# A change to a kernel

A Trainium2 kernel in raw Bass for eight cores. Each change is traced through the code before it is run; then its result is given, and at the end why.

## The inputs

From the reference program:

~~~python
kernel_name = 'mk_seq_preln_d1_jaxref_1024_7fe36c'
def setup_inputs(seed: int = 0):
    np.random.seed(seed)
    _w = jnp.asarray
    def _L0_attn_setup():
        import jax, jax.numpy as jnp
        import numpy as np
        C_EXP = 8.0
        key = jax.random.key(seed)
        k1, k2, k3, k4 = jax.random.split(key, 4)
        B, T, D = (8, 4096, 1024)
        x = jax.random.normal(k1, (B, T, D), dtype=jnp.float32)
        W_r = jax.random.normal(k2, (D, D), dtype=jnp.float32) * (1.0 / np.sqrt(D))
        W_i = jax.random.normal(k3, (D, D), dtype=jnp.float32) * (1.0 / np.sqrt(D))
        lambd = jax.random.normal(k4, (D,), dtype=jnp.float32)
        return {'x': x, 'W_r': W_r, 'W_i': W_i, 'lambd': lambd}
    _L0_attn_in = _L0_attn_setup()
    def _L0_ffn_setup():
        import jax, jax.numpy as jnp
        import numpy as np
        EPS = 1e-06
        LN_EPS = 1e-05
        def _absmean_core(W):
            gamma = jnp.mean(jnp.abs(W)) + EPS
            Ws = W / gamma
            Wq = jnp.sign(Ws) * jnp.minimum(jnp.round(jnp.abs(Ws)), 1.0)
            return (Wq, gamma)
        @jax.custom_vjp
        def absmean(W):
            return _absmean_core(W)[0]
        def _absmean_fwd(W):
            Wq, gamma = _absmean_core(W)
            return (Wq, gamma)
        def _absmean_bwd(gamma, g):
            return (g / gamma,)
        absmean.defvjp(_absmean_fwd, _absmean_bwd)
        def layernorm(x, w, b, eps=LN_EPS):
            mu = jnp.mean(x, axis=-1, keepdims=True)
            var = jnp.mean((x - mu) ** 2, axis=-1, keepdims=True)
            return (x - mu) * jax.lax.rsqrt(var + eps) * w + b
        key = jax.random.key(seed)
        k1, k2, k3 = jax.random.split(key, 3)
        d, h = (1024, 4096)
        B, T = (8, 2048)
        return {'x': jax.random.normal(k1, (B, T, d), jnp.float32), 'W_fc': jax.random.normal(k2, (h, d), jnp.float32), 'ln_w': jnp.ones((h,), jnp.float32), 'ln_b': jnp.zeros((h,), jnp.float32), 'W_proj': jax.random.normal(k3, (d, h), jnp.float32)}
    _L0_ffn_in = _L0_ffn_setup()
    _d = {
        "L0_attn_x": _L0_attn_in["x"],
        "L0_attn_W_r": _L0_attn_in["W_r"],
        "L0_attn_W_i": _L0_attn_in["W_i"],
        "L0_attn_lambd": _L0_attn_in["lambd"],
        "L0_ffn_W_fc": _L0_ffn_in["W_fc"],
        "L0_ffn_ln_w": _L0_ffn_in["ln_w"],
        "L0_ffn_ln_b": _L0_ffn_in["ln_b"],
        "L0_ffn_W_proj": _L0_ffn_in["W_proj"],
    }
    _x0 = _d["L0_attn_x"]
    _d["L0_attn_x"] = jax.random.normal(jax.random.fold_in(jax.random.key(seed), 1), (16, 2048, 1024), dtype=_x0.dtype)
    del _x0
    return _d
~~~

## The kernel

This version passes the check below. Parts that the changes do not touch are left out, as marked.

~~~python
import numpy as np
from contextlib import ExitStack
import concourse.bass as bass
import concourse.mybir as mybir
from concourse.bass_utils import run_bass_kernel_spmd
F32 = mybir.dt.float32
BF16 = mybir.dt.bfloat16
FP8 = mybir.dt.float8e4
I8 = mybir.dt.int8
AF = mybir.ActivationFunctionType
ALU = mybir.AluOpType
AXX = mybir.AxisListType.X
D = 1024
ND = 8
H = 4096
NH = 32
T = 512
NSUP = 8
EPS = 1e-5
QEPS = 1e-6
FC_PLACE = ("F0 G0 Q0 P0 F1 P1 P2 X0 F2 P3 X1 G1 F3 P4 X2 P5 "
            "F4 G2 P6 P7 F5 X3 L0 G3 F6 L1 R0 G4 F7 G5 G6 G7").split()
ABS_DVE = (3, 4, 5, 6, 7, 8, 9, 10, 11, 14, 16, 23, 27, 31)
def fc_steps():
    steps, loaded, summed, asked = [], 0, 0, {}
    free = set()
    def load(h):
        nonlocal loaded
        while loaded < NH and loaded % 8 in free:
            free.discard(loaded % 8)
            asked[loaded] = h
            loaded += 1
    nxt = 0
    for h in range(-1, NH):
        quant, sums = [], []
        upto = 4 if h < 0 else min(NH, 4 + -(-3 * (h + 1) // 2))
        while nxt < upto:
            quant.append(nxt)
            if FC_PLACE[nxt][0] == "P":
                free.add(int(FC_PLACE[nxt][1]))
                load(max(h, 0))
            nxt += 1
        todo = 0 if h < 0 or h == 20 else NH if h == 30 else 2
        while todo and summed in asked and asked[summed] + (1 if h == 30 else 4) <= h:
            n = summed
            on_dve = n % 3 != 2 if n < 9 else n % 4 == 3 and h < 22
            sums.append((n, "vector" if on_dve else "scalar"))
            free.add(n % 8)
            summed += 1
            load(h)
            todo -= 1
        steps.append((quant, sums))
    assert summed == NH and nxt == NH
    return steps
STEPS = fc_steps()
WP_SUMS = [s for _, sums in STEPS for s in sums]
def wp_of(n):
    return 8 + n if n < 24 else n - 24
def reload_slots():
    rot = [f"P{s}" for s in range(2, 8)] + ["A0", "A1", "Q0"]
    turn = {"A0": -3, "A1": -2, "Q0": -1}
    had = {f"P{s}": s for s in range(8)}
    slot, before = {}, {}
    for i in range(8, NH):
        z = min((z for z in rot if z[0] != "P" or 4 * int(z[1]) > i), key=lambda z: turn.get(z, int(z[1])))
        slot[i], before[i] = z, had.get(z)
        turn[z], had[z] = 100 + i, i
    return slot, before
RELOAD, RELOAD_BEFORE = reload_slots()
QB_ORDER = (3, 0, 1, 2)
def n_qa_fc(h):
    return h // 4 + 1 if h % 4 == 3 else h - h // 4 + 1
def n_qa_wp(i):
    return 8 + i // 4 + 1 if i % 4 == 3 else 24 + i - i // 4 + 1
def n_qb_wp(i):
    return NH + 4 * (i // 4) + QB_ORDER.index(i % 4) + 1
def n_abs_fc(h):
    return sum((j in ABS_DVE) == (h in ABS_DVE) for j in range(h + 1))
def n_abs_wp(n):
    eng = WP_SUMS[n][1]
    first = len(ABS_DVE) if eng == "vector" else NH - len(ABS_DVE)
    return first + sum(e == eng for _, e in WP_SUMS[:n + 1])
def n_st(k, which, c):
    return 8 * which + c + 1 if k == 0 else 16 + which * 4 + c // 2 + 1
def n_prep(k, which, c):
    return (2 * k + which) * 8 + c + 1
def n_add(k, c):
    return 7 * (k - 2) + max(c, 1)
def n_ln1(k, c):
    return (1, 2, 3, 3, 4, 4, 5, 5)[c] if k == 0 else 5 + (k - 1) * 8 + c + 1
def n_ln2(k, c):
    return c // 2 + 1 if k == 0 else 4 + (k - 1) * 8 + c + 1
def build_nc():
    nc = bass.Bass("TRN2", target_bir_lowering=False, detect_race_conditions=True)
    es = ExitStack()
    Xd = nc.dram_tensor("x", [NSUP, 128, ND * T], F32, kind="ExternalInput")
    WR = nc.dram_tensor("wr", [ND, 128, D], F32, kind="ExternalInput")
    WI = nc.dram_tensor("wi", [ND, 128, D], F32, kind="ExternalInput")
    WFC = nc.dram_tensor("wfc", [NH, 128, D], F32, kind="ExternalInput")
    WP = nc.dram_tensor("wp", [NH, 128, D], F32, kind="ExternalInput")
    LAM = nc.dram_tensor("lam", [128, ND], F32, kind="ExternalInput")
    LNW = nc.dram_tensor("lnw", [128, NH], F32, kind="ExternalInput")
    LNB = nc.dram_tensor("lnb", [128, NH], F32, kind="ExternalInput")
    Yd = nc.dram_tensor("y", [NSUP, 128, ND * T], F32, kind="ExternalOutput")
    sb = lambda name, shape, dt: es.enter_context(nc.sbuf_tensor(name, shape, dt))
    wr_q = sb("wr_q", [128, ND * D], BF16)
    wi_q = sb("wi_q", [128, ND * D], BF16)
    wfc_f = sb("wfc_f", [128, 8 * D], F32)
    wp_f = sb("wp_f", [128, 8 * D], F32)
    g_f = sb("g_f", [128, 8 * D], F32)
    xb = [sb("xb0", [128, ND * T], F32), sb("xb1", [128, ND * T], F32)]
    ln_f = [sb("ln0", [128, 2 * D], F32), sb("ln1", [128, 2 * D], F32)]
    t_a = sb("t_a", [128, 2 * T], F32)
    t_q = sb("t_q", [128, 2 * T], F32)
    rs_t = sb("rs_t", [128, T], F32)
    mb_t = sb("mb_t", [128, T], F32)
    r3_t = sb("r3_t", [128, 2 * T], F32)
    stx = sb("stx", [128, 2 * T], BF16)
    stq = sb("stq", [128, 2 * T], BF16)
# ... lines 120 to 132 left out
    acc = sb("acc", [128, 2 * NH], F32)
    thr = sb("thr", [128, 4], F32)
    cst = sb("cst", [128, 3], F32)
    gp = es.enter_context(nc.psum_tensor("gp", [128, 4 * T], F32))
    yp = es.enter_context(nc.psum_tensor("yp", [128, 2 * T], F32))
    pY = [yp[:, 0:T], yp[:, T:2 * T]]
    pS = es.enter_context(nc.psum_tensor("pS", [128, T], F32))
    pQ = es.enter_context(nc.psum_tensor("pQ", [128, T], F32))
# ... lines 141 to 147 left out
    stx_8 = stx[:, :].bitcast(I8)
    qi_place = [qi[:, 0:D], qi[:, D:2 * D], stx_8[:, 0:D], stx_8[:, D:2 * D]]
    ch = lambda buf, c: buf[:, c * T:(c + 1) * T]
    bank = lambda b: gp[:, b * T:(b + 1) * T]
    two = lambda ap: ap.rearrange("p (a t) -> p a t", a=2)
    both = lambda r: r[:, :].unsqueeze(1).to_broadcast([128, 2, T])
    regions = {"F": wfc_f, "P": wp_f, "G": g_f, "X": xb[1], "A": ln_f[0], "L": ln_f[1], "Q": gsq_f, "R": r3_t}
    def place(name):
        n = int(name[1])
        return regions[name[0]][:, n * D:(n + 1) * D]
    sem = lambda name: es.enter_context(nc.semaphore(name))
    d_x = [[sem(f"d_x{k}{c}") for c in range(ND)] for k in range(2)]
    d_lam, d_lnw, d_lnb = sem("d_lam"), sem("d_lnw"), sem("d_lnb")
    d_wr = [sem(f"d_wr{e}") for e in range(ND)]
    d_wi = [sem(f"d_wi{e}") for e in range(ND)]
    d_pl = {z: sem("d_" + z) for z in FC_PLACE}
    d_re = {z: sem("d_r" + z) for z in dict.fromkeys(RELOAD.values())}
    d_y = [sem(f"d_y{d}") for d in range(ND)]
    p_st, p_st3 = sem("p_st"), sem("p_st3")
    p_bc = [None, sem("p_bc1"), sem("p_bc2"), sem("p_bc3")]
    p_gate, p_fc, p_y, p_tot, p_cw = sem("p_gate"), sem("p_fc"), sem("p_y"), sem("p_tot"), sem("p_cw")
    a_step, a_clam, a_sq = sem("a_step"), sem("a_clam"), sem("a_sq")
    a_s = [None, sem("a_s1"), sem("a_s2")]
    a_hi = [None, sem("a_hi1"), sem("a_hi2")]
    a_so = [None, sem("a_so1"), sem("a_so2"), sem("a_so3")]
    a_m2 = [None, sem("a_m21"), sem("a_m22"), sem("a_m23")]
    a_mb = [None, sem("a_mb1"), sem("a_mb2"), sem("a_mb3")]
    a_rs = [None, sem("a_rs1"), sem("a_rs2"), sem("a_rs3")]
    a_gr, a_a, a_a2, a_l3, a_e5 = sem("a_gr"), sem("a_a"), sem("a_a2"), sem("a_l3"), sem("a_e5")
    a_gelu, a_gs, a_abs, a_qa = sem("a_gelu"), sem("a_gs"), sem("a_abs"), sem("a_qa")
    v_step, v_one, v_lnwb, v_cp = sem("v_step"), sem("v_one"), sem("v_lnwb"), sem("v_cp")
    v_var = [None, sem("v_var1"), sem("v_var2"), sem("v_var3")]
    v_mix = [None, sem("v_mix1"), sem("v_mix2"), sem("v_mix3")]
    v_ln1, v_ln2 = sem("v_ln1"), sem("v_ln2")
    v_sx = [None, sem("v_sx1"), sem("v_sx2")]
    v_ss = [None, sem("v_ss1"), sem("v_ss2")]
    v_lo = [None, sem("v_lo1"), sem("v_lo2")]
    v_q, v_qm, v_scan, v_x1 = sem("v_q"), sem("v_qm"), sem("v_scan"), sem("v_x1")
    v_gs, v_sc, v_ev0, v_ev = sem("v_gs"), sem("v_sc"), sem("v_ev0"), sem("v_ev")
    v_abs, v_inv, v_qa, v_qb, v_cwo, v_cw = (sem("v_abs"), sem("v_inv"), sem("v_qa"), sem("v_qb"),
                                             sem("v_cwo"), sem("v_cw"))
    sum_x = [None, ch(t_a, 0), rs_t[:, :]]
    sum_s = [None, ch(t_a, 1), mb_t[:, :]]
    sq_at = [None, [ch(t_q, 0), ch(t_q, 1)], [stx[:, :].bitcast(F32), stq[:, :].bitcast(F32)]]
    def x_landed(E, k, c):
        if k < 2:
            E.wait_ge(d_x[k][c & ~1], 16)
        else:
            E.wait_ge(d_x[k % 2][c], 16 * (k // 2 + (c % 2 == 0)))
    def abs_done(E, h):
        E.wait_ge(v_abs if h in ABS_DVE else a_abs, n_abs_fc(h))
    def qa_fc_done(E, h):
        E.wait_ge(v_qa if h % 4 == 3 else a_qa, n_qa_fc(h))
    def qa_wp_done(E, i):
        E.wait_ge(v_qa if i % 4 == 3 else a_qa, n_qa_wp(i))
    def wp_abs_done(E, n):
        E.wait_ge(v_abs if WP_SUMS[n][1] == "vector" else a_abs, n_abs_wp(n))
    wp_landed_value = lambda n: 32 + 16 * (n // 8)
    CW_AT = {3: (0, 1), 5: (1, 4)}
    of_s = lambda k, which: 2.0 if k < 2 else 1.0
    of_q = lambda k, which: 16 if k < 2 else 1
    halves = lambda row: row[:, :].bitcast(BF16)
    late = lambda k: 8 if k == 0 else 0
    def half_norms(h0):
        left, out = 2 * ND, {}
        for h in range(h0, NH - 1):
            out[h] = -(-left // (NH - 1 - h))
            left -= out[h]
        assert left == 0
        return out
    def sync(E):
        for c in range(0, ND, 2):
            E.dma_start(xb[0][:, c * T:(c + 2) * T], Xd[0, :, c * T:(c + 2) * T]).then_inc(d_x[0][c], 16)
        E.dma_start(lam_pp[:, :], LAM[:, :]).then_inc(d_lam, 16)
        E.dma_start(lnw_pp[:, :], LNW[:, :]).then_inc(d_lnw, 16)
        E.dma_start(lnb_pp[:, :], LNB[:, :]).then_inc(d_lnb, 16)
        E.wait_ge(d_wi[1], 16)
        for h in range(NH):
            E.dma_start(place(FC_PLACE[h]), WFC[h, :, :]).then_inc(d_pl[FC_PLACE[h]], 16)
        loaded, free = 0, set()
        def wp_load(n):
            E.dma_start(place(f"P{n % 8}"), WP[wp_of(n), :, :]).then_inc(d_pl[f"P{n % 8}"], 16)
        for quant, sums in STEPS:
            for h in quant:
                z = FC_PLACE[h]
                if z[0] == "X":
                    c = 2 * int(z[1])
                    qa_fc_done(E, h)
                    E.dma_start(xb[1][:, c * T:(c + 2) * T], Xd[1, :, c * T:(c + 2) * T]).then_inc(d_x[1][c], 16)
                if z[0] == "P":
                    free.add(int(z[1]))
                    while loaded < 8 and loaded in free:
                        qa_fc_done(E, FC_PLACE.index(f"P{loaded}"))
                        wp_load(loaded)
                        loaded += 1
            for n, _ in sums:
                if n < 24:
                    wp_abs_done(E, n)
                    wp_load(n + 8)
        for k in range(NSUP):
# ... lines 248 to 256 left out
    def gpsimd(E):
# ... lines 258 to 261 left out
        for i in range(8, NH):
            z = RELOAD[i]
            if RELOAD_BEFORE[i] is not None:
                qa_wp_done(E, RELOAD_BEFORE[i])
            elif z == "Q0":
                E.wait_ge(p_st3, 8)
            else:
                E.wait_ge(p_fc, NH)
            E.dma_start(place(z), WP[i, :, :]).then_inc(d_re[z], 16)
    def tensor(E):
        def gates_mm(k, e):
            q = e % 2
            for half, wq in ((0, wr_q), (1, wi_q)):
# ... lines 275 to 281 left out
                for d in range(ND):
                    if e == 0 and half == 0:
                        E.wait_ge(v_ln1, n_ln1(k, d))
                    m = E.matmul(bank(b), wq[:, e * D + d * 128:e * D + (d + 1) * 128], ch(ln[k % 2], d),
                                 start=(d == 0), stop=(d == ND - 1))
                    if half == 1 and d == ND - 1:
                        m.then_inc(p_gate, 1)
        def fc_group(k, h):
            b = h % 4
            if k == 0:
                E.wait_ge(v_qb, h + 1)
            if h >= 4:
                E.wait_ge(a_gelu, k * NH + h - 3)
# ... lines 295 to 303 left out
        def stat_pair(k, which, c, buf):
            E.wait_ge(a_sq, n_prep(k, which, c + 1))
            for first, src in ((0, stx), (64, stq)):
                for j in range(2):
                    m, one = ch(src, j), ones_bf
                    if first == 0:
                        m, one = ch(xb[k % 2], c + j), ones_f
                    mm = E.matmul(buf[first + 32 * j:first + 32 * j + 32, :], one[:, 0:32], m,
                                  start=(c == 0), stop=(c == ND - 2))
                    if first and j:
                        mm.then_inc(p_st, 1)
        def stat_full(c):
            E.wait_ge(a_sq, n_prep(0, 1, c))
            E.matmul(pS[:, :], ones_f[:, :], ch(xb[0], c), start=(c == 0), stop=(c == ND - 1))
            E.matmul(pQ[:, :], ones_bf[:, :], ch(stq, c % 2), start=(c == 0), stop=(c == ND - 1)).then_inc(p_st, 1)
        def spread(n, src, bS, bQ):
            parts = ch(halves(src), 1)
            E.matmul(bS[:, :], ones_bf[0:64, :], parts[0:64, :], start=True, stop=True)
            E.matmul(bQ[:, :], ones_bf[64:128, :], parts[64:128, :], start=True, stop=True).then_inc(p_bc[n], 1)
        def gather(k, which, bS, bQ):
            for b, src, n in ((bS, stx, 1), (bQ, stq, 2)):
                E.wait_ge(a_hi[which], 2 * (k - 2) + n)
                E.wait_ge(v_lo[which], 2 * (k - 2) + n)
                for j in range(2):
                    m = E.matmul(b[:, :], ones_bf[:, :], ch(src, j), start=(j == 0), stop=(j == 1))
            m.then_inc(p_bc[which], 1)
        def stat3(k, b):
# ... lines 331 to 336 left out
            for n in (0, 2):
                for first, src in ((0, lambda j: ch(g_sb, 4 * b + j)), (64, lambda j: ch(gsq, j))):
                    for j in (n, n + 1):
                        at = first + 32 * (j - n)
                        m = E.matmul(pS[at:at + 32, :], ones_bf[:, 0:32], src(j),
                                     start=(b == 0 and j < 2), stop=(b == NH // 4 - 1 and j >= 2))
                        if first and j == 3:
                            m.then_inc(p_st3, 1)
        def total(n):
            E.matmul(pY[0][:, 0:NH], ones_f[:, :], acc[:, n * NH:(n + 1) * NH], start=True, stop=True).then_inc(p_tot, 1)
        def feed(k):
            for h in range(NH):
                fc_group(k, h)
                if h >= 4 and h % 4 == 0:
                    stat3(k, h // 4 - 1)
                if k == 0 and h == 30:
                    for eng in ("scalar", "vector"):
                        wp_abs_done(E, max(n for n, s in enumerate(WP_SUMS) if s[1] == eng))
                    E.wait_ge(a_mb[1], 2)
                    total(1)
                n = h - late(k)
                if k == 0:
                    if n in (2, 4, 6, 8):
                        if n == 2:
                            E.wait_ge(v_inv, 1)
                        stat_pair(1, 0, n - 2, pY[0])
                    if n == 9:
                        E.wait_ge(v_mix[1], 1)
                        spread(1, rs_t, pY[0], pY[1])
                elif k + 1 < NSUP and n == 9:
                    E.wait_ge(v_ev0, k * ND)
                    gather(k + 1, 1, pY[0], pY[1])
        def y_part(k, d, kh0, kh1):
            b = d % 2
            if kh0 == 0:
# ... lines 372 to 381 left out
                if k == 0:
                    E.wait_ge(v_qb, NH + 4 * d + 4)
            for kh in range(kh0, kh1):
                if d == 0:
# ... lines 386 to 390 left out
        def half(k, n):
            y_part(k, n // 2, n % 2 * 16, n % 2 * 16 + 16)
        def cw_mm(d0, d1):
            if d0 == 0:
                E.wait_ge(v_var[3], 1)
                E.wait_ge(v_lnwb, 2)
            else:
                E.wait_ge(v_cwo, 1 if d0 == 1 else 2)
            for d in range(d0, d1):
                E.wait_ge(v_qb, NH + 4 * d + 4)
                for kh in range(NH):
                    m = E.matmul(pQ[:, 4 * d:4 * d + 4], wp_q[:, (d * NH + kh) * 128:(d * NH + kh + 1) * 128],
                                 lnwb[:, 4 * kh:4 * kh + 4], start=(kh == 0), stop=(kh == NH - 1))
            m.then_inc(p_cw, 1)
        def spread3(k):
            E.wait_ge(v_mix[3], k + 1)
            E.wait_ge(v_var[2], k + 1)
            spread(3, rs3_t, pS, pQ)
# ... lines 409 to 424 left out
        for k in range(1, NSUP):
            for e in range(ND):
# ... lines 427 to 433 left out
                else:
                    half(k - 1, e - 1 if k > 1 else e - 2)
                    if k == 1 and e in CW_AT:
                        cw_mm(*CW_AT[e])
                if k == 1 and e in (4, 6):
                    if e == 4:
                        E.wait_ge(a_mb[3], k)
# ... lines 441 to 472 left out
    def scalar(E):
        steps = 0
        def stepped():
            E.wait_ge(a_step, steps)
        def prep(k, which, c):
            sl = c % 2
            if which == 0:
                x_landed(E, k, c)
            else:
                E.wait_ge(v_x1, k * ND + c + 1)
            if k or which or c >= 2:
                before = (k, which, c - 2) if c >= 2 else (k, 0, ND - 2 + sl) if which else (k - 1, 1, ND - 2 + sl)
                E.wait_ge(p_st, n_st(*before))
            E.activation(ch(stq, sl), ch(xb[k % 2], c), AF.Square).then_inc(a_sq, 1)
        def square(k, which, c):
            if which == 1:
                if c == 0:
                    E.wait_ge(v_x1, k * ND)
                x_landed(E, k, c)
            else:
                E.wait_ge(v_x1, k * ND + c + 1)
                if c == 0:
                    E.wait_ge(p_bc[1], k)
            if c >= 2:
                E.wait_ge(v_ss[which], n_add(k, c - 2))
            E.activation(sq_at[which][c % 2], ch(xb[k % 2], c), AF.Square).then_inc(a_s[which], 1)
        def rounded_sums(k, which):
            E.wait_ge(v_sx[which], n_add(k, 7))
            if which == 2:
                E.wait_ge(v_ss[2], n_add(k, 6))
            else:
                E.wait_ge(p_bc[2], k - 1)
            E.activation(ch(stx, 0), sum_x[which], AF.Copy).then_inc(a_hi[which], 1)
            E.wait_ge(v_ss[which], n_add(k, 7))
            E.activation(ch(stq, 0), sum_s[which], AF.Copy).then_inc(a_hi[which], 1)
        def sums_out(n, buf, dst):
            E.activation(ch(halves(dst), 0), buf[:, :], AF.Copy).then_inc(a_so[n], 1)
        def row_mean(n, bS, size, RS, MB, of):
            E.activation(RS[:, :], bS[:, :], AF.Square, scale=of / size).then_inc(a_m2[n], 1)
            E.activation(MB[:, :], bS[:, :], AF.Copy, scale=-of / size).then_inc(a_mb[n], 1)
        def row_rs(n, count, RS):
            nonlocal steps
            E.wait_ge(v_var[n], count)
            E.activation(RS[:, :], RS[:, :], AF.Ln, bias=cst[:, 0:1]).then_inc(a_step, 1)
            steps += 1
            stepped()
            E.activation(RS[:, :], RS[:, :], AF.Exp, scale=-0.5).then_inc(a_rs[n], 1)
        def table_for(func):
            E.activation(cst[:, 1:2], cst[:, 0:1], func)
        def act_1(k, e):
            nonlocal steps
            pair = gp[:, 2 * (e % 2) * T:(2 * (e % 2) + 2) * T]
            E.wait_ge(p_gate, k * ND + e + 1)
            E.activation(pair, pair, AF.Exp, scale=-1.0).then_inc(a_step, 1)
            steps += 1
            return steps
        def act_2(k, e, first):
            nonlocal steps
# ... lines 531 to 545 left out
        def e5(k, e):
            E.wait_ge(v_qm, k * ND + e + 1)
            E.activation(ch(t_q, e % 2), ch(t_q, e % 2), AF.Exp).then_inc(a_e5, 1)
        def l3(k, e):
            if k:
                E.wait_ge(a_a2, (k - 1) * ND + e + 1)
                E.activation(ch(t_q, e % 2), ch(t_q, e % 2), AF.Ln, scale=-1.0, bias=1.0).then_inc(a_l3, 1)
            else:
                E.wait_ge(v_q, e + 1)
                E.activation(ch(t_q, e % 2), ch(t_q, e % 2), AF.Ln, bias=1.0).then_inc(a_l3, 1)
        def gate_step(k, e, mid):
            first = act_1(k, e)
            mid()
            if e:
                e5(k, e - 1)
            act_2(k, e, first)
            if e >= 2:
                second_sums(k, e - 2)
            l3(k, e)
        def second_sums(k, c):
            if k < 2:
                prep(k, 1, c)
            else:
                square(k, 2, c)
        def gate_tail(k):
            e5(k, 7)
            second_sums(k, 6)
            second_sums(k, 7)
        absn = 0
        def sum_abs(src, col, junk):
            nonlocal absn
            E.activation(junk, src, AF.Abs, accum_out=acc[:, col:col + 1]).then_inc(a_abs, 1)
            absn += 1
        def fc_abs(h, junk):
            E.wait_ge(d_pl[FC_PLACE[h]], 16)
            if junk is None:
                if absn:
                    E.wait_ge(a_abs, absn)
                sum_abs(place(FC_PLACE[h]), h, yp[:, :])
            else:
                E.wait_ge(a_abs, absn - 1)
                sum_abs(place(FC_PLACE[h]), h, junk)
        def scaled(src, sl, col, before):
            if before > 0:
                E.wait_ge(v_qb, before)
            E.activation(qi_place[sl], src, AF.Copy, scale=thr[:, col + 1:col + 2]).then_inc(a_qa, 1)
        def fc_scaled(h):
            E.wait_ge(d_pl[FC_PLACE[h]], 16)
            scaled(place(FC_PLACE[h]), h % 4, 0, h - 3)
        def wp_scaled(i):
            if i < 8:
                E.wait_ge(d_pl[f"P{i}"], 80)
                src = place(f"P{i}")
            else:
                z = RELOAD[i]
                E.wait_ge(d_re[z], 16 * sum(RELOAD[j] == z for j in range(8, i + 1)))
                src = place(z)
            scaled(src, i % 4, 2, n_qb_wp(i - 4) if i >= 4 else 28 + i + 1)
        def wp_step(n):
            for i in range(4 * n, 4 * n + 3):
                wp_scaled(i)
        junked = []
        def wp_abs(n):
            s, i = n % 8, wp_of(n)
            E.wait_ge(d_pl[f"P{s}"], wp_landed_value(n))
            if i >= 8:
                sum_abs(place(f"P{s}"), NH + i, place(f"P{s}"))
            else:
                if len(junked) >= 2:
                    E.wait_ge(a_abs, junked[-2])
                sum_abs(place(f"P{s}"), NH + i, (t_a, t_q)[len(junked) % 2][:, :])
                junked.append(absn)
        def feed(k):
            table_for(AF.Gelu)
            if k and k + 1 < NSUP:
                for c in range(2):
                    square(k + 1, 1, c)
            for h in range(NH):
                if k == 0:
                    quant, sums = STEPS[h + 1]
                    for j in quant:
                        if j % 4 != 3:
                            fc_scaled(j)
                    if h % 4 == 0:
                        qa_fc_done(E, FC_PLACE.index(f"G{h // 4}"))
                    for n, eng in sums:
                        if eng == "scalar":
                            wp_abs(n)
                E.wait_ge(p_fc, k * NH + h + 1)
                if h == 0 and k:
                    E.wait_ge(p_y, k * ND)
                E.activation(ch(g_sb, h), bank(h % 4), AF.Gelu).then_inc(a_gelu, 1)
                if k and h % 2:
                    E.wait_ge(a_gelu, k * NH + h + 1)
                    E.wait_ge(p_st3, (k * NH + h) // 4)
                    E.activation(ch(gsq, h % 4), ch(g_sb, h), AF.Square).then_inc(a_gs, 1)
                n = h - late(k)
                if k + 1 < NSUP:
                    if k == 0 and 0 <= n < ND:
                        prep(1, 0, n)
                    if k and 2 <= n < ND:
                        square(k + 1, 1, n)
                    if n == 8:
                        if k == 0:
                            E.wait_ge(p_st, n_st(1, 0, 6))
                            E.wait_ge(v_ln2, n_ln2(k, 7))
                            sums_out(1, pY[0], rs_t)
                        else:
                            rounded_sums(k + 1, 1)
                    if n == 10:
                        E.wait_ge(p_bc[1], k + 1)
                        E.wait_ge(v_ln2, n_ln2(k, 7))
                        row_mean(1, pY[0], D, rs_t, mb_t, of_s(k + 1, 1))
                    if n == 11:
                        row_rs(1, k + 2, rs_t)
        E.wait_ge(d_lam, 16)
        E.wait_ge(v_one, 1)
        E.activation(lnmc[:, :], lam_pp[:, :], AF.Exp, scale=-1.0).then_inc(a_step, 1)
        steps += 1
        stepped()
        E.activation(lnmc[:, :], lnmc[:, :], AF.Ln, bias=1.0).then_inc(a_step, 1)
        steps += 1
        stepped()
        E.activation(lnmc[:, :], lnmc[:, :], AF.Ln, scale=8.0).then_inc(a_clam, 1)
        for c in range(ND):
            prep(0, 0, c)
        E.wait_ge(a_clam, 1)
        E.wait_ge(p_st, n_st(0, 0, 7))
        row_mean(1, pY[0], D, rs_t, mb_t, 1.0)
        row_rs(1, 1, rs_t)
        E.wait_ge(a_mb[1], 1)
        E.wait_ge(v_var[1], 1)
        for h in range(3):
            fc_abs(h, None)
        for e in range(ND):
            gate_step(0, e, lambda: None)
        e5(0, 7)
        prep(0, 1, 6)
        for h in (12, 13):
            fc_abs(h, None)
        prep(0, 1, 7)
        E.wait_ge(p_st, n_st(0, 1, 7))
        E.wait_ge(v_ln1, n_ln1(0, 7))
        row_mean(2, pS, D, rs_t, mb_t, 32.0)
        fc_abs(15, None)
        row_rs(2, 1, rs_t)
        fc_abs(17, None)
        E.wait_ge(v_x1, ND)
        for h in (*range(18, 23), *range(24, 27), *range(28, 31)):
            fc_abs(h, (t_q, t_a)[absn % 2][:, :])
        E.wait_ge(a_abs, absn)
        E.wait_ge(v_inv, 1)
        for j in STEPS[0][0]:
            if j % 4 != 3:
                fc_scaled(j)
        feed(0)
        E.wait_ge(v_inv, 2)
        wp_step(0)
        for k in range(1, NSUP):
            def mid(e):
                if e == 0:
                    E.wait_ge(p_st3, k * 8)
                    if k == 1:
                        qa_fc_done(E, FC_PLACE.index("R0"))
                    else:
                        E.wait_ge(v_ev, (k - 1) * ND)
                    sums_out(3, pS, rs3_t)
                if e == 1:
                    E.wait_ge(p_bc[3], k)
                    row_mean(3, pS, H, rs3_t, rm3_t, 1.0 / 16)
                    row_rs(3, k, rs3_t)
                if k == 1 and e < 7:
                    wp_step(e + 1)
            if k == 1:
                E.wait_ge(a_abs, absn)
            table_for(AF.Exp)
            for e in range(ND):
                gate_step(k, e, lambda: mid(e))
            gate_tail(k)
            if k == 1:
                E.wait_ge(p_st, n_st(k, 1, 6))
                E.wait_ge(v_ln1, n_ln1(k, 7))
                sums_out(2, pS, rs_t)
            else:
                rounded_sums(k, 2)
            E.wait_ge(p_bc[2], k)
            row_mean(2, pS, D, rs_t, mb_t, of_s(k, 2))
            row_rs(2, k + 1, rs_t)
            if k == 1:
                E.wait_ge(v_qb, 2 * NH)
            feed(k)
        table_for(AF.Exp)
        E.wait_ge(p_st3, NSUP * 8)
        E.wait_ge(v_ev, (NSUP - 1) * ND)
        sums_out(3, pS, rs3_t)
        E.wait_ge(p_bc[3], NSUP)
        row_mean(3, pS, H, rs3_t, rm3_t, 1.0 / 16)
        row_rs(3, NSUP, rs3_t)
    def vector(E):
        steps = 0
        slots = 0
        def stepped():
            E.wait_ge(v_step, steps)
        def step(ins):
            nonlocal steps
            ins.then_inc(v_step, 1)
            steps += 1
        def tmp_slot():
            nonlocal slots
            slots += 1
            return ch(tmp, slots % 2)
        def variance(n, count, bQ, size, RS):
            E.wait_ge(a_m2[n], count)
            E.scalar_tensor_tensor(RS[:, :], bQ[:, :], 1.0 / size, RS[:, :], ALU.mult, ALU.subtract).then_inc(v_var[n], 1)
        def add_x(k, which, c):
            src = xb[k % 2]
            if which == 1:
                if c == 1:
# ... lines 764 to 770 left out
            if c > 1:
                E.wait_ge(v_sx[which], n_add(k, c - 1))
            E.tensor_tensor(sum_x[which], ch(src, 0) if c == 1 else sum_x[which], ch(src, c), ALU.add
                            ).then_inc(v_sx[which], 1)
        def add_s(k, which, c):
            E.wait_ge(a_s[which], (k - 2) * ND + c + 1)
            if c > 1:
                E.wait_ge(v_ss[which], n_add(k, c - 1))
            E.tensor_tensor(sum_s[which], sq_at[which][0] if c == 1 else sum_s[which], sq_at[which][c % 2], ALU.add
                            ).then_inc(v_ss[which], 1)
        def remainder(k, which, n):
            E.wait_ge(a_hi[which], 2 * (k - 2) + n + 1)
            full, at = ((sum_x, stx), (sum_s, stq))[n]
            E.tensor_tensor(ch(at, 1), full[which], ch(at, 0), ALU.subtract).then_inc(v_lo[which], 1)
        def mixed(n, count, buf, dst):
            E.wait_ge(a_so[n], count)
            E.scalar_tensor_tensor(ch(halves(dst), 1), ch(halves(dst), 0), cst[:, 2:3], buf[:, :], ALU.mult, ALU.add
                                   ).then_inc(v_mix[n], 1)
        def row_mb(n, count, RS, MB):
            E.wait_ge(a_rs[n], count)
            E.wait_ge(a_mb[n], count)
            step(E.tensor_tensor(MB[:, :], MB[:, :], RS[:, :], ALU.mult))
            stepped()
        def norm_first(k, c):
            tt = tmp_slot()
            step(E.tensor_tensor(tt, ch(xb[k % 2], c), rs_t[:, :], ALU.mult))
            return tt, steps
        def norm_second(k, c, tt, at, done):
            E.wait_ge(v_step, at)
            E.tensor_tensor(ch(ln[k % 2], c), tt, mb_t[:, :], ALU.add).then_inc(done, 1)
        def norm(k, c, done):
            norm_second(k, c, *norm_first(k, c), done)
        def norm_pair(k, c, done, count):
            src, out = xb[k % 2][:, c * T:(c + 2) * T], ln[k % 2][:, c * T:(c + 2) * T]
            if count:
                E.wait_ge(done, count)
            step(E.tensor_tensor(two(tmp[:, :]), two(src), both(rs_t), ALU.mult))
            stepped()
            E.tensor_tensor(two(out), two(tmp[:, :]), both(mb_t), ALU.add).then_inc(done, 1)
        def g_q(e):
            q = e % 2
            E.wait_ge(a_a, e + 1)
            if e >= 2:
                E.wait_ge(v_x1, e - 1)
            E.scalar_tensor_tensor(ch(t_q, q), ch(t_a, q), -1.0, ch(t_a, q), ALU.mult, ALU.mult).then_inc(v_q, 1)
        def g_qm(k, e):
            q = e % 2
            E.wait_ge(a_l3, k * ND + e + 1)
            E.scalar_tensor_tensor(ch(t_q, q), ch(t_q, q), 0.5, bank(2 * q + 1), ALU.mult, ALU.subtract).then_inc(v_qm, 1)
        def g_scan(k, e):
            q = e % 2
            E.wait_ge(a_a, k * ND + e + 1)
            E.wait_ge(a_e5, k * ND + e + 1)
            step(E.tensor_tensor(ch(t_q, q), ch(t_q, q), ch(ln[k % 2], e), ALU.mult))
            stepped()
            init = 0.0 if k % 4 == 0 else carry[:, e:e + 1]
            E.tensor_tensor_scan(ch(t_q, q), ch(t_a, q), ch(t_q, q), init, ALU.mult, ALU.add).then_inc(v_scan, 1)
        def g_x1(k, e):
            q = e % 2
            E.wait_ge(v_scan, k * ND + e + 1)
            E.tensor_copy(carry[:, e:e + 1], t_q[:, q * T + T - 1:q * T + T])
            E.tensor_tensor(ch(xb[k % 2], e), ch(xb[k % 2], e), ch(t_q, q), ALU.add).then_inc(v_x1, 1)
        def gate_step(k, e):
            if e:
                g_scan(k, e - 1)
            if k == 0:
                g_q(e)
            if e:
                g_x1(k, e - 1)
            g_qm(k, e)
        def gsquare(k, h):
            E.wait_ge(a_gelu, k * NH + h + 1)
            if k * NH + h >= 4:
                E.wait_ge(p_st3, (k * NH + h) // 4)
            if k == 0 and h == 0:
                qa_fc_done(E, FC_PLACE.index("Q0"))
            E.tensor_tensor(ch(gsq, h % 4), ch(g_sb, h), ch(g_sb, h), ALU.mult).then_inc(v_gs, 1)
        def gscale(k, h):
            if h % 4 == 0:
                E.wait_ge(p_st3, k * 8 + h // 4 + 1)
            E.tensor_scalar_mul(ch(g_sb, h), ch(g_sb, h), lnw_pp[:, h:h + 1]).then_inc(v_sc, 1)
        def evac_first(k, d):
            tt = tmp_slot()
            E.wait_ge(p_y, k * ND + d + 1)
            E.tensor_tensor(tt, pY[d % 2][:, :], rs3_t[:, :], ALU.mult).then_inc(v_ev0, 1)
            return tt
        def evac(k, d):
            evac_rest(k, d, evac_first(k, d))
        def evac_rest(k, d, tt):
            E.wait_ge(v_ev0, k * ND + d + 1)
            if k == 0:
                E.wait_ge(v_cw, 1 if d < 1 else 2 if d < 4 else 3)
            step(E.scalar_tensor_tensor(tt, rm3_t[:, :], cws[:, 2 * d:2 * d + 1], tt, ALU.mult, ALU.add))
            stepped()
            E.scalar_tensor_tensor(ch(xb[k % 2], d), tt, cws[:, 2 * d + 1:2 * d + 2], ch(xb[k % 2], d),
                                   ALU.add, ALU.add).then_inc(v_ev, 1)
        def inverse(n):
            col = 2 * n
            E.wait_ge(p_tot, n + 1)
            step(E.tensor_reduce(thr[:, col:col + 1], pY[0][:, 0:NH], AXX, ALU.add))
            stepped()
            step(E.tensor_scalar(thr[:, col:col + 1], thr[:, col:col + 1], 32.0 / (H * D), QEPS, ALU.mult, ALU.add))
            stepped()
            E.reciprocal(thr[:, col + 1:col + 2], thr[:, col:col + 1]).then_inc(v_inv, 1)
            E.wait_ge(v_inv, n + 1)
        def sum_abs(src, col):
            E.tensor_reduce(acc[:, col:col + 1], src, AXX, ALU.add, apply_absolute_value=True).then_inc(v_abs, 1)
        def fc_abs(h):
            E.wait_ge(d_pl[FC_PLACE[h]], 16)
            sum_abs(place(FC_PLACE[h]), h)
        def rounded(sl, dst):
            E.tensor_scalar(dst, qi_place[sl], 1.0, -1.0, ALU.min, ALU.max, saturate=False).then_inc(v_qb, 1)
        def fc_quant(h):
            if h % 4 == 3:
                if h >= 4:
                    E.wait_ge(v_qb, h - 3)
                E.wait_ge(d_pl[FC_PLACE[h]], 16)
                E.tensor_scalar_mul(qi_place[h % 4], place(FC_PLACE[h]), thr[:, 1:2]).then_inc(v_qa, 1)
            qa_fc_done(E, h)
            rounded(h % 4, wfc_q[:, h * D:(h + 1) * D])
        def wp_step(n):
            i = 4 * n + 3
            E.wait_ge(v_qb, n_qb_wp(i - 4) if n else 28 + i + 1)
            if i < 8:
                E.wait_ge(d_pl[f"P{i}"], 80)
                src = place(f"P{i}")
            else:
                z = RELOAD[i]
                E.wait_ge(d_re[z], 16 * sum(RELOAD[j] == z for j in range(8, i + 1)))
                src = place(z)
            E.tensor_scalar_mul(qi_place[3], src, thr[:, 3:4]).then_inc(v_qa, 1)
            for j in QB_ORDER:
                if j == 3:
                    qa_wp_done(E, 4 * n - 2 if n else 0)
                qa_wp_done(E, 4 * n + j)
                rounded(j, wp_q[:, (4 * n + j) * D:(4 * n + j + 1) * D])
        def cw_out(n, d0, d1):
            E.wait_ge(p_cw, n)
            E.tensor_copy(cw[:, 4 * d0:4 * d1], pQ[:, 4 * d0:4 * d1]).then_inc(v_cwo, 1)
            E.wait_ge(v_cwo, n)
            v = cw[:, 4 * d0:4 * d1].rearrange("p (a two) -> p a two", two=2)
            E.tensor_tensor(cws[:, 2 * d0:2 * d1], v[:, :, 0], v[:, :, 1], ALU.add).then_inc(v_cw, 1)
        def feed(k):
            fill = half_norms(14 + late(k)) if k + 1 < NSUP else {}
            at, open_ = 0, None
            for h in range(NH):
                if k == 0:
                    quant, sums = STEPS[h + 1]
                    for j in quant:
                        fc_quant(j)
                    for n, eng in sums:
                        if eng == "vector":
                            E.wait_ge(d_pl[f"P{n % 8}"], wp_landed_value(n))
                            sum_abs(place(f"P{n % 8}"), NH + wp_of(n))
                    if h == 30:
                        inverse(1)
                if k == 0 and h - late(k) == 9:
                    mixed(1, k + 1, pY[0], rs_t)
                if k and k + 1 < NSUP:
                    if 1 <= h < ND:
                        add_x(k + 1, 1, h)
                    if 2 <= h <= ND:
                        add_s(k + 1, 1, h - 1)
                    if h == 9:
                        remainder(k + 1, 1, 0)
                        remainder(k + 1, 1, 1)
                if k == 0 or h % 2 == 0:
                    gsquare(k, h)
                if h >= 4:
                    gscale(k, h - 4)
                n = h - late(k)
                if k + 1 < NSUP:
                    if n == 10:
                        E.wait_ge(p_bc[1], k + 1)
                        variance(1, k + 2, pY[1], of_q(k + 1, 1) * D, rs_t)
                    if n == 13:
                        row_mb(1, k + 2, rs_t, mb_t)
                    for _ in range(fill.get(h, 0)):
                        c = at // 2
                        if at % 2 == 0:
                            if k == 0 and c % 4 == 0:
                                qa_fc_done(E, FC_PLACE.index(f"L{c // 4}"))
                            x_landed(E, k + 1, c)
                            open_ = norm_first(k + 1, c)
                        else:
                            norm_second(k + 1, c, *open_, v_ln1)
                        at += 1
# ... lines 958 to 967 left out
        lnwb_v = lnwb[:, :].rearrange("p (c four) -> p c four", four=4)
        for j, src in ((0, lnw_pp), (2, lnb_pp)):
            step(E.tensor_copy(lnwb_v[:, :, j], src[:, :]))
            stepped()
            E.tensor_tensor(lnwb_v[:, :, j + 1], src[:, :], lnwb_v[:, :, j], ALU.subtract).then_inc(v_lnwb, 1)
        for c in range(ND):
            x_landed(E, 0, c)
# ... lines 975 to 1004 left out
        for k in range(1, NSUP):
            tt = None
            for e in range(ND):
                if k == 1 and e in (4, 6):
                    evac(0, (e - 4) // 2)
                if e == 0:
# ... lines 1011 to 1013 left out
                if e == 1:
                    E.wait_ge(p_bc[3], k)
                    variance(3, k, pQ, 16 * H, rs3_t)
                    row_mb(3, k, rs3_t, rm3_t)
                if k == 1 and e < 7:
                    wp_step(e + 1)
                gate_step(k, e)
                if k == 1 and e in CW_AT:
                    cw_out(1 if e == 3 else 2, *CW_AT[e])
                if k > 1:
                    if e in (3, 5):
                        evac(k - 1, (e - 3) // 2)
                    if e == 7:
                        tt = evac_first(k - 1, 2)
                    if e >= 2:
                        add_x(k, 2, e - 1)
                    if e >= 3:
                        add_s(k, 2, e - 2)
            if k == 1:
                evac(0, 2)
                cw_out(3, 4, 8)
            if k == 1:
                g_scan(k, 7)
                g_x1(k, 7)
                evac(k - 1, 3)
                mixed(2, k, pS, rs_t)
            else:
                g_scan(k, 7)
                g_x1(k, 7)
                evac_rest(k - 1, 2, tt)
                add_x(k, 2, 7)
                add_s(k, 2, 6)
                add_s(k, 2, 7)
                tt = evac_first(k - 1, 3)
                remainder(k, 2, 0)
                remainder(k, 2, 1)
                evac_rest(k - 1, 3, tt)
            E.wait_ge(p_bc[2], k)
            variance(2, k + 1, pQ, of_q(k, 2) * D, rs_t)
            evac(k - 1, 4)
            row_mb(2, k + 1, rs_t, mb_t)
            for c in range(5):
                norm(k, c, v_ln2)
            evac(k - 1, 5)
            if k == 1:
                E.wait_ge(a_qa, 48)
                E.wait_ge(v_qa, 16)
            for c in range(5, ND):
                norm(k, c, v_ln2)
            evac(k - 1, 6)
            evac(k - 1, 7)
            feed(k)
        k = NSUP - 1
        for h in range(NH - 4, NH):
            gscale(k, h)
        mixed(3, NSUP, pS, rs3_t)
        E.wait_ge(p_bc[3], NSUP)
        variance(3, NSUP, pQ, 16 * H, rs3_t)
        row_mb(3, NSUP, rs3_t, rm3_t)
        for d in range(ND):
            evac(k, d)
    with nc.Block() as blk:
        blk.sync(sync)
        blk.tensor(tensor)
        blk.vector(vector)
        blk.scalar(scalar)
        blk.gpsimd(gpsimd)
    es.close()
    return nc
_NC_CACHE = None
def kernel(L0_attn_x, L0_attn_W_r, L0_attn_W_i, L0_attn_lambd,
           L0_ffn_W_fc, L0_ffn_ln_w, L0_ffn_ln_b, L0_ffn_W_proj):
    global _NC_CACHE
    f32 = lambda a: np.asarray(a, dtype=np.float32)
    x = f32(L0_attn_x).reshape(16, 4, T, ND, 128).transpose(0, 1, 4, 3, 2)
    x = np.ascontiguousarray(x).reshape(16 * 4, 128, ND * T)
    tiles = lambda w, m, c: np.ascontiguousarray(
        f32(w).reshape(m, 128, c, 128).transpose(0, 3, 2, 1))
    wr = tiles(L0_attn_W_r, ND, ND).reshape(ND, 128, D)
    wi = tiles(L0_attn_W_i, ND, ND).reshape(ND, 128, D)
    wfc = tiles(L0_ffn_W_fc, NH, ND).reshape(NH, 128, D)
    wp = tiles(L0_ffn_W_proj, ND, NH).reshape(ND, 128, 4, 8, 128).transpose(0, 2, 1, 3, 4)
    wp = np.ascontiguousarray(wp).reshape(NH, 128, D)
    lam = np.ascontiguousarray(f32(L0_attn_lambd).reshape(ND, 128).T)
    lnw = np.ascontiguousarray(f32(L0_ffn_ln_w).reshape(NH, 128).T)
    lnb = np.ascontiguousarray(f32(L0_ffn_ln_b).reshape(NH, 128).T)
    if _NC_CACHE is None:
        _NC_CACHE = build_nc()
    nc = _NC_CACHE
    in_maps = []
    for c in range(8):
        in_maps.append({
# ... lines 1106 to 1111 left out
    y = y.reshape(16, 4, 128, ND, T).transpose(0, 1, 4, 3, 2).reshape(16, 4 * T, D)
    return np.ascontiguousarray(y, dtype=np.float32)
~~~

## The check

Each version is built for the chip and then run in the instruction-level simulator with its race detector on. The run must end, and the outputs must be finite and agree with the reference within bounds. A version can fail by a data race, a semaphore race, a deadlock, NaN or inf, wrong values, a read of memory that it has not written, or a refusal by the build. The simulator fills memory that was never written with NaN and refuses most reads of bytes that still belong to an earlier tile.

## Change 1, to the kernel above

~~~diff
--- before.py
+++ after.py
@@ -67,11 +67,16 @@
         turn[z], had[z] = 100 + i, i
     return slot, before
 RELOAD, RELOAD_BEFORE = reload_slots()
-QB_ORDER = (3, 0, 1, 2)
+QB_ORDER = (3, 1, 0, 2)
+def fc_on_vector(h):
+    return h % 4 == 3 or h >= 16 and h % 4 == 1
+def wp_on_vector(i):
+    return i % 2 == 1
 def n_qa_fc(h):
-    return h // 4 + 1 if h % 4 == 3 else h - h // 4 + 1
+    return sum(fc_on_vector(j) == fc_on_vector(h) for j in range(h + 1))
 def n_qa_wp(i):
-    return 8 + i // 4 + 1 if i % 4 == 3 else 24 + i - i // 4 + 1
+    before = sum(fc_on_vector(h) == wp_on_vector(i) for h in range(NH))
+    return before + i // 2 + 1
 def n_qb_wp(i):
     return NH + 4 * (i // 4) + QB_ORDER.index(i % 4) + 1
 def n_abs_fc(h):
@@ -197,9 +202,9 @@
     def abs_done(E, h):
         E.wait_ge(v_abs if h in ABS_DVE else a_abs, n_abs_fc(h))
     def qa_fc_done(E, h):
-        E.wait_ge(v_qa if h % 4 == 3 else a_qa, n_qa_fc(h))
+        E.wait_ge(v_qa if fc_on_vector(h) else a_qa, n_qa_fc(h))
     def qa_wp_done(E, i):
-        E.wait_ge(v_qa if i % 4 == 3 else a_qa, n_qa_wp(i))
+        E.wait_ge(v_qa if wp_on_vector(i) else a_qa, n_qa_wp(i))
     def wp_abs_done(E, n):
         E.wait_ge(v_abs if WP_SUMS[n][1] == "vector" else a_abs, n_abs_wp(n))
     wp_landed_value = lambda n: 32 + 16 * (n // 8)
@@ -602,7 +607,7 @@
                 src = place(z)
             scaled(src, i % 4, 2, n_qb_wp(i - 4) if i >= 4 else 28 + i + 1)
         def wp_step(n):
-            for i in range(4 * n, 4 * n + 3):
+            for i in (4 * n, 4 * n + 2):
                 wp_scaled(i)
         junked = []
         def wp_abs(n):
@@ -624,7 +629,7 @@
                 if k == 0:
                     quant, sums = STEPS[h + 1]
                     for j in quant:
-                        if j % 4 != 3:
+                        if not fc_on_vector(j):
                             fc_scaled(j)
                     if h % 4 == 0:
                         qa_fc_done(E, FC_PLACE.index(f"G{h // 4}"))
@@ -696,7 +701,7 @@
         E.wait_ge(a_abs, absn)
         E.wait_ge(v_inv, 1)
         for j in STEPS[0][0]:
-            if j % 4 != 3:
+            if not fc_on_vector(j):
                 fc_scaled(j)
         feed(0)
         E.wait_ge(v_inv, 2)
@@ -881,7 +886,7 @@
         def rounded(sl, dst):
             E.tensor_scalar(dst, qi_place[sl], 1.0, -1.0, ALU.min, ALU.max, saturate=False).then_inc(v_qb, 1)
         def fc_quant(h):
-            if h % 4 == 3:
+            if fc_on_vector(h):
                 if h >= 4:
                     E.wait_ge(v_qb, h - 3)
                 E.wait_ge(d_pl[FC_PLACE[h]], 16)
@@ -889,16 +894,16 @@
             qa_fc_done(E, h)
             rounded(h % 4, wfc_q[:, h * D:(h + 1) * D])
         def wp_step(n):
-            i = 4 * n + 3
-            E.wait_ge(v_qb, n_qb_wp(i - 4) if n else 28 + i + 1)
-            if i < 8:
-                E.wait_ge(d_pl[f"P{i}"], 80)
-                src = place(f"P{i}")
-            else:
-                z = RELOAD[i]
-                E.wait_ge(d_re[z], 16 * sum(RELOAD[j] == z for j in range(8, i + 1)))
-                src = place(z)
-            E.tensor_scalar_mul(qi_place[3], src, thr[:, 3:4]).then_inc(v_qa, 1)
+            for i in (4 * n + 3, 4 * n + 1):
+                E.wait_ge(v_qb, n_qb_wp(i - 4) if n else 28 + i + 1)
+                if i < 8:
+                    E.wait_ge(d_pl[f"P{i}"], 80)
+                    src = place(f"P{i}")
+                else:
+                    z = RELOAD[i]
+                    E.wait_ge(d_re[z], 16 * sum(RELOAD[j] == z for j in range(8, i + 1)))
+                    src = place(z)
+                E.tensor_scalar_mul(qi_place[i % 4], src, thr[:, 3:4]).then_inc(v_qa, 1)
             for j in QB_ORDER:
                 if j == 3:
                     qa_wp_done(E, 4 * n - 2 if n else 0)
@@ -1056,8 +1061,8 @@
                 norm(k, c, v_ln2)
             evac(k - 1, 5)
             if k == 1:
-                E.wait_ge(a_qa, 48)
-                E.wait_ge(v_qa, 16)
+                qa_wp_done(E, 30)
+                qa_wp_done(E, 31)
             for c in range(5, ND):
                 norm(k, c, v_ln2)
             evac(k - 1, 6)
~~~

### Trace

1. The hunks, in order.
 - Helpers: `QB_ORDER` becomes (3, 1, 0, 2). `fc_on_vector` and `wp_on_vector` are new, and `n_qa_fc` and `n_qa_wp` are recomputed from them (semaphores a_qa, v_qa).
 - `qa_fc_done` and `qa_wp_done` choose the semaphore by the new predicates.
 - Scalar `wp_step`: tiles 4n and 4n+2 only.
 - Scalar `feed(0)` and the `STEPS[0][0]` loop: skip what `fc_on_vector` names.
 - Vector `fc_quant`: the multiply also covers h = 17, 21, 25, 29 (qi_place[1]).
 - Vector `wp_step`: multiplies 4n+3, then 4n+1 (qi_place[3], qi_place[1]; sources P, A, Q places).
 - Vector tail for k == 1: waits for tiles 30 and 31 in place of the constants 48 and 16.

2. Totals. `fc_on_vector` holds for 3, 7, ..., 31 (8 tiles) and 17, 21, 25, 29 (4 tiles), so 12 on vector and 20 on scalar. Each side of wp has 16. Final a_qa = 20 + 16 = 36, final v_qa = 12 + 16 = 28. `qa_wp_done(E, 30)` asks a_qa for 20 + 15 + 1 = 36; `qa_wp_done(E, 31)` asks v_qa for 12 + 15 + 1 = 28. Both equal the totals, so the k == 1 tail waits for everything and can be met.

3. fc counts. Both engines take fc tiles in ascending h, since `quant` lists ascend. `n_qa_fc(17)` counts 3, 7, 11, 15, 17 = 5, which is the fifth vector increment. `n_qa_fc(18)` is 19 tiles minus 5 = 14, and scalar has done 14 by then. Prefix counts agree with issue order on each engine.

4. Staging slots in fc. Does vector's h = 17 overwrite qi_place[1] while tile 13 is still being clamped? `E.wait_ge(v_qb, h - 3)` asks for 14, and `rounded` of tile 13 is the fourteenth increment. Scalar's `scaled` for other slots keeps `h - 3` as before. The operands are a place in F32, an int8 slot and `thr[:, 1:2]`, the same kinds used for h % 4 == 3. `E.wait_ge(d_pl[FC_PLACE[h]], 16)` precedes the read of the source.

5. `n_qb_wp` with the new order. Vector clamps in the order 3, 1, 0, 2, and `QB_ORDER.index` gives 1, 2, 3, 4 for those. n_qb_wp(3) = 33, n_qb_wp(1) = 34, n_qb_wp(0) = 35, n_qb_wp(2) = 36, matching the issue order of `rounded`. Scalar tile 4 waits v_qb ≥ 35, when tile 0 has been clamped; tile 6 waits 36. Vector tile 7 waits 33 and tile 5 waits 34, both its own earlier increments. For n = 0 the waits are 32 and 30, fc increments. Slot reuse is guarded, and no cycle shows.

6. `n_qa_wp` for the vector tiles against issue order. The loop is `for i in (4 * n + 3, 4 * n + 1):`, so the increments of v_qa after the 12 fc ones are: tile 3 → 13, tile 1 → 14, tile 7 → 15, tile 5 → 16, tile 11 → 17, tile 9 → 18. The formula `before + i // 2 + 1` gives tile 1 → 13, tile 3 → 14, tile 5 → 15, tile 7 → 16, tile 9 → 17. Within each pair the values are swapped. Waiting for tile 4n+3 means both are done; waiting for tile 4n+1 only means tile 4n+3 is done. Which waiters are hurt?

7. Vector's own clamp. For n = 0, j = 3 waits v_qa ≥ 14, so both multiplies have completed; j = 1 then waits 13, already met, and tile 1's multiply is already covered by the 14. For n = 1 the waits are 16 then 15. At n = 7, 28 then 27. The order in `QB_ORDER`, with 3 first, covers this reader. The extra line `qa_wp_done(E, 4 * n - 2 if n else 0)` names an even tile on a_qa, whose count is right: tile 2 → 20 + 1 + 1 = 22, scalar's order being 0, 2, 4, 6.

8. The gpsimd waiter. It runs `if RELOAD_BEFORE[i] is not None: qa_wp_done(E, RELOAD_BEFORE[i])` and then `E.dma_start(place(z), WP[i, :, :])`. Working `reload_slots` by hand: i = 8, 9, 10 take A0, A1, Q0 (no earlier tile); 11 takes P3 after tile 3; 12 takes P4 after 4; 13 takes P5 after 5; 14 takes P6 after 6; 15 takes P7 after 7; 16 takes A0 after 8; 17 takes A1 after 9; 18 takes Q0 after 10; 19 takes P5 after 13; 23 takes A1 after 17; 25 takes P7 after 21.
 Predecessors of the form 4n+1 are 5, 9, 13, 17, 21.

9. Following i = 13. The wait is v_qa ≥ 12 + 2 + 1 = 15. The increment that brings v_qa to 15 is tile 7's multiply, which reads P7. Tile 5's multiply, `E.tensor_scalar_mul(qi_place[i % 4], src, thr[:, 3:4])` with src = `place("P5")`, is issued after it and brings 16. Once tile 7 ends, gpsimd may start a DMA write of tile 13 into P5 while vector reads tile 5 from it.
 Do earlier gpsimd waits close this? i = 11 asks v_qa 14 and i = 12 asks a_qa 20 + 2 + 1 = 23 (scalar tile 4). Scalar's tile 4 waits for v_qb 35, which comes from wp_step(0). None depends on tile 5's multiply. The lines left out of gpsimd come before this loop and cannot supply a later completion of the wp multiply unless they wait beyond it; the loop itself is printed.

10. Other trips. i = 17 waits v_qa ≥ 17, met by tile 11, while tile 9 in A1 is the eighteenth increment. i = 19 asks 19 against tile 13's 20, i = 23 asks 21 against 22, i = 25 asks 23 against 24. At i = 19 a preceding wait for a higher count might help, but i = 15 (tile 7: v_qa 16) is below 20 and i = 18 is on a_qa for tile 10, so it stays open too. The i = 15 wait of 16 comes after the i = 13 DMA has been issued, too late to order it.

11. Even tiles and 4n+3 tiles in gpsimd (3, 4, 6, 7, 8, 10 and on) get right or stronger counts, and all values are reachable. Does the mismatch hang anything? No: no asked `v_qa` value is above the final 28, and no cycle shows. Values might still be right in time, since the Trainium skill puts SWDGE first-byte latency near 1 µs; a detector that asks for an order does not accept that.

12. Weighing. Slots, clamps, totals and the tail agree. The fault is the swapped pair in `n_qa_wp`: the reload DMA for tiles 13, 17, 19, 23 and 25 is unordered with vector's read of the same SBUF place. First met at P5, tile 13. Forecast: the race detector reports a data race between the gpsimd DMA write and the vector multiply; wrong values would only be a later consequence.

Verdict before the run: it fails with a data race (chance of passing: 5 in 100).

### Result

The version failed with a data race.

~~~text
RaceCondition: Single-core race (core 0)
WRITE(wp_f) without proper synchronization with prior op READ(wp_f) which is DVE instruction #255, but this WRITE is only synchronized with DVE instructions through #254. The current op is SDMA packets on SWDGE queue 0 (qPoolDynamic) engines 0,1,2,3,4,5,6,7,8,9,10,11,12,13,14,15 (#21 on engine 0).
Prior Instruction I-8120 : DVE TensorScalarPtr out=[dt.int8@qi_set+1024:[[2048, 128], [1, 1024]]] in=[dt.float32@wp_f_set+5120:[[8192, 128], [1, 1024]], dt.float32@thr_set+3:[[4, 128], [1, 1]]] op0=AluOpType.mult reverse0=False op1=AluOpType.bypass reverse1=False apply_transpose=False is_tensor_scalar_addr=False is_scalar_tensor_tensor=False is_tensor_tensor_scan=False negate_second_output=False  update:S[v_qa]++1
Current Instruction I-13530 :  PL DMACopy out=[dt.float32@wp_f_set+5120:[[8192, 128], [1, 1024]]] in=[dt.float32@wp_set+1703936:[[1024, 128], [1, 1024]]] queue=qPoolDynamic mode=Copy oob_is_err=True cce_op=AluOpType.bypass single_packet=False ant_dge_precooked=False  update:S[d_rP5]+=16
~~~

## Trying a fix

Steps 6 and 9 found it: DVE #255 is tile 5's multiply reading `wp_f_set+5120` (P5), the Pool DMA signalling `d_rP5` writes tile 13 there, and its wait of 15 covers only #254, tile 7's multiply. Issuing 4n+1 first makes every `n_qa_wp` count true.

~~~diff
--- before.py
+++ after.py
@@ -895,5 +895,5 @@
             rounded(h % 4, wfc_q[:, h * D:(h + 1) * D])
         def wp_step(n):
-            for i in (4 * n + 3, 4 * n + 1):
+            for i in (4 * n + 1, 4 * n + 3):
                 E.wait_ge(v_qb, n_qb_wp(i - 4) if n else 28 + i + 1)
                 if i < 8:
~~~

Tiles 1, 3, 5, 7 now raise `v_qa` to 13, 14, 15, 16, so the reloads of tiles 13, 17, 19, 23 and 25 each wait for the multiply that read their place. `QB_ORDER` still matches the clamp order, and the slot waits name earlier `v_qb` increments. Vector now needs tile 4n+1 first, which is also loaded first, so no cycle is expected. The remaining risk is a fault hidden behind the first, perhaps against a left-out wait. Chance of passing: 90 in 100.

The patched version passed the check.

The pass confirms that the one swapped loop line gives the reloads the order they lacked, and the check found no second fault behind it; the patched version was not run on a chip. It cures the fault and keeps the split of the work. `QB_ORDER` still clamps tile 4n+3 first, so the first clamp of each step follows both multiplies, as before. The code shows no other place to mend.

## Why change 1 failed

The rule, from the code and the message: a reload must be ordered after the read of the bytes it overwrites. Where only a wait on a count gives that order, the count must be at least the one that the reader raises in issue order; a higher one, as for tiles 4n+3 here, is also safe. Before the change, tiles 4n+1 were multiplied on scalar in ascending order, so the `a_qa` counts matched. Harm on a chip is possible, since nothing there orders the DMA and the read; DMA start-up time may hide it (not run).

The trace in hindsight. Steps 8 and 9 decided it: predecessor 5 for tile 13, and a wait of 15 that tile 7 meets before tile 5 brings 16. Both steps hold.

Recounted: totals 36 and 28; `n_qa_fc(17)` = 5; `n_qb_wp` 33, 34, 35, 36; the reload predecessors 5, 9, 13, 17, 21; waits 17, 19, 21, 23 against 18, 20, 22, 24. One remark in step 5 is false: `QB_ORDER.index` gives 0, 1, 2, 3, and the `+ 1` in `n_qb_wp` makes 1, 2, 3, 4; the values 33 to 36 stand. The remark in step 11 that timing might leave the values right is a guess that no run tests.

Step 9 left the unseen gpsimd lines open; the message shows they add no order. The sites in step 10 have the same fault by the code, but the run stopped at the first; the ascending order in the patched version removes them all.

To carry over. When work moves to another engine and a closed-form count serves the waits, list the increments in issue order and see that each waiter's value is not below its own tile's increment unless something else gives the order, including waiters on other engines such as the reload DMAs here.
